# A change to a kernel

A Trainium2 kernel in raw Bass for eight cores. Each change is traced through the code before it is run; then its result is given, and at the end why.

## The inputs

From the reference program:

~~~python
kernel_name = 'mk_dlrm_tower_d1_rec_r8_9a5cf5'
~~~

The reference program's inputs, by name, type and shape, before any split over the cores:

~~~text
dense_ctx: float32 [512, 16]
ids: int32 [512, 48]
tbl_0: float32 [125000, 32]
tbl_1: float32 [1250, 32]
tbl_2: float32 [1000, 32]
tbl_3: float32 [1000, 32]
tbl_4: float32 [125000, 32]
tbl_5: float32 [1250, 32]
tbl_6: float32 [1250, 32]
tbl_7: float32 [1250, 32]
tbl_8: float32 [1250, 32]
tbl_9: float32 [12500, 32]
tbl_10: float32 [1000, 32]
tbl_11: float32 [1250, 32]
tbl_12: float32 [1250, 32]
tbl_13: float32 [1250, 32]
tbl_14: float32 [1000, 32]
tbl_15: float32 [12500, 32]
tbl_16: float32 [12500, 32]
tbl_17: float32 [125000, 32]
tbl_18: float32 [1000, 32]
tbl_19: float32 [12500, 32]
tbl_20: float32 [125000, 32]
tbl_21: float32 [125000, 32]
tbl_22: float32 [12500, 32]
tbl_23: float32 [1250, 32]
tbl_24: float32 [1000, 32]
tbl_25: float32 [1000, 32]
tbl_26: float32 [1000, 32]
tbl_27: float32 [12500, 32]
tbl_28: float32 [1000, 32]
tbl_29: float32 [12500, 32]
tbl_30: float32 [1250, 32]
tbl_31: float32 [125000, 32]
tbl_32: float32 [1250, 32]
tbl_33: float32 [12500, 32]
tbl_34: float32 [1250, 32]
tbl_35: float32 [1000, 32]
tbl_36: float32 [1250, 32]
tbl_37: float32 [12500, 32]
tbl_38: float32 [1250, 32]
tbl_39: float32 [1250, 32]
tbl_40: float32 [1000, 32]
tbl_41: float32 [1000, 32]
tbl_42: float32 [12500, 32]
tbl_43: float32 [1000, 32]
tbl_44: float32 [12500, 32]
tbl_45: float32 [1000, 32]
tbl_46: float32 [1250, 32]
tbl_47: float32 [1000, 32]
W_top1: float32 [208, 512]
b_top1: float32 [512]
W_top2: float32 [512, 256]
b_top2: float32 [256]
W_top3: float32 [256, 1]
L0_rec_W0: float32 [2304, 128]
L0_rec_b0: float32 [128]
L0_rec_W1: float32 [3072, 128]
L0_rec_b1: float32 [128]
~~~

## The kernel

This version passes the check below. Parts that the changes do not touch are left out, as marked.

~~~python
from collections import namedtuple
from contextlib import ExitStack
import numpy as np
import concourse.bass as bass
from concourse import mybir
F32 = mybir.dt.float32
F32R = mybir.dt.float32r
F16 = mybir.dt.float16
I32 = mybir.dt.int32
ALU = mybir.AluOpType
ACT = mybir.ActivationFunctionType
AX_X = mybir.AxisListType.X
CORES = 8
NF, K = 48, 32
BATCH = 512 // CORES
C0, HID = 128, 64
N = 512
TB = N // K
TILES = BATCH // TB
NB = 6
NG = 16
NJ1 = HID // NG
HALF = N // 2
N1, N2, ND = 512, 256, 16
M1, M2 = N1 // 128, N2 // 128
O_ROW = 64
LANES0 = O_ROW + NF
X0_ROWS = [slice(0, O_ROW), slice(O_ROW, LANES0)]
GATHERS0 = TB // 2
QUARTER = HALF // 2
FPG = 128 // TB
GATHERS = NF // FPG
IDS = GATHERS0 + (TILES - 1) * GATHERS
XLO = 64
XROWS = XLO + NF
COVER = [
# ... lines 37 to 54 left out
CH0, CH1 = sum(NI0), NB * NJ1
SEL_A1, SEL_A0, SEL_B = 0, NJ1, NJ1 + 2
NSEL = SEL_B + NB
W_LOTS = [[slice(0, NB), slice(NB, CH0)], [slice(NB * j, NB * (j + 1)) for j in range(NJ1)]]
B_PARTS = [(0, 3), (3, NB)]
WARM_UP = 11
Step = namedtuple("Step", "q layer tile j half D P F")
def make_steps():
    plan = [
        (0, 0, 0, 0, 2, 0, 4), (0, 0, 1, 0, 2, 0, 2), (0, 0, 0, 1, 0, 3, 3), (0, 0, 1, 1, 0, 2, 2),
        (1, 0, 0, 0, 0, 3, 3), (1, 0, 1, 0, 0, 3, 3), (1, 0, 0, 1, 0, 3, 3), (1, 0, 1, 1, 0, 3, 3),
    ]
    layer_1 = [
        [None, None, (1, 3, 2), (1, 3, 2)],
        [(1, 3, 2), (1, 3, 2), (2, 3, 1), (1, 3, 2)],
        [(0, 4, 2), (1, 4, 1), (2, 3, 1), (0, 4, 2)],
        [(0, 4, 2), (1, 4, 1), (2, 3, 1), (2, 2, 2)],
    ]
    layer_0 = [(1, 3, 2), (1, 2, 1)]
    for t, kinds in enumerate(layer_1):
        if t:
            plan += [(1, t, j, None, *kinds[j]) for j in range(2)]
        if t < TILES - 1:
            plan += [(0, t + 1, j, None, *layer_0[j]) for j in range(2)]
        plan += [(1, t, j, None, *kinds[j]) for j in range(2, NJ1)]
    return [Step(q, *p) for q, p in enumerate(plan)]
STEPS = make_steps()
for _s in STEPS:
    assert _s.F >= 1 and _s.D + _s.P + _s.F == (NB if _s.layer else NI0[_s.j])
assert not STEPS[0].P
D_MOST, P_MOST, F_MOST = 2, 4, 2
DEPTH = 3
CP_DEPTH = 2
GATHERS_FIRST = 2
GATHER_AFTER = (3, 5, 7, 7, 9, 10, 11, 12, 13, 15)
assert GATHERS_FIRST + len(GATHER_AFTER) == (TILES - 2) * GATHERS
SPLIT_LOTS = [[slice(lot.start, lot.stop - min(s.F for s in STEPS if (s.layer, s.j) == (layer, j)))
               for j, lot in enumerate(lots)] for layer, lots in enumerate(W_LOTS)]
def find(layer, tile, j, half=None):
    return next(s for s in STEPS if (s.layer, s.tile, s.j) == (layer, tile, j) and s.half in (None, half))
def before(kind, q):
    return sum({"D": s.D, "P": s.P, "F": s.F}[kind] for s in STEPS[:max(q, 0)])
def steps_with(kind, q):
    return sum({"D": s.D, "P": s.P}[kind] > 0 for s in STEPS[:max(q + 1, 0)])
def lots_of(count):
    return [slice(i, min(i + 2, count)) for i in range(0, count, 2)]
def product_lots(s):
    return lots_of(s.P) if s.P == P_MOST else [slice(0, s.P)]
def cols(s):
    return (0, N) if s.half is None else (s.half * HALF, HALF)
def closes(s):
    return s.j == (NJ1 - 1 if s.layer else len(NI0) - 1)
A_DEPTH = 3
RELU_AFTER = NJ1 - 2
MAKE = {s.q: (s.q - A_DEPTH, 0) for s in STEPS}
MAKE[find(0, 0, 1, 1).q] = (0, 2)
MAKE[find(1, 0, 0, 0).q] = (find(0, 0, 0, 1).q, 5)
MAKE[find(0, 1, 0).q] = (find(1, 0, 0, 1).q, 2)
MAKE[find(1, 0, 0, 1).q] = (find(1, 0, 0, 0).q, 5)
for _t in range(2, TILES):
    MAKE[find(0, _t, 0).q] = (find(1, _t - 1, 0).q, 4)
for _t in range(1, TILES):
    MAKE[find(1, _t, 0).q] = (find(1, _t - 1, NJ1 - 2).q, 5)
for _s in STEPS[A_DEPTH + 1:]:
    MAKE[_s.q] = max(MAKE[_s.q], MAKE[_s.q - 1])
SPLIT_X_AFTER = {2: find(1, 0, 2), 3: find(1, 1, 3)}
def pair_lanes():
    rows = np.full((2, CH0, 128), -1)
    done = set()
    for j in range(2):
        for i in range(NI0[j]):
            for big_f in range(len(COVER)):
                for lane, g in enumerate(COVER[big_f][j]):
                    f = NB * big_f + i
                    if (min(f, g), max(f, g)) in done:
                        continue
                    done.add((min(f, g), max(f, g)))
                    rows[0, NB * j + i, NG * big_f + lane] = f * NF + g
                    if f != g:
                        rows[1, NB * j + i, NG * big_f + lane] = g * NF + f
    assert len(done) == NF * (NF + 1) // 2
    return rows
def selections():
    a0 = np.zeros((128, 2, 128), np.float32)
    a1 = np.zeros((128, NJ1, 128), np.float32)
    b = np.zeros((128, NB, 128), np.float32)
    for lane in range(128):
        big_f, big_g = divmod(lane, NG)
        for j in range(2):
            g = COVER[big_f][j][big_g]
            a0[[g, XLO + g], j, lane] = 1
        for j in range(NJ1):
            a1[[NJ1 * big_g + j, HID + NJ1 * big_g + j], j, lane] = 1
        for i in range(NB):
            b[[NB * big_f + i, O_ROW + NB * big_f + i], i, lane] = 1
    return np.concatenate([a1, a0, b], axis=1).reshape(128, -1).astype(np.float16)
def tower_kernel(nc, tables, ids, select, w0_fg, w0_gf, w1, bias, dense_t, wt1, bt1, wt2, bt2, wt3, y):
    with ExitStack() as ctx:
        def sb(name, shape, dt):
            return ctx.enter_context(nc.sbuf_tensor(name, shape, dt))
        def bank(name):
            return ctx.enter_context(nc.psum_tensor(name, [128, N], F32))
        def sem(name):
            return ctx.enter_context(nc.semaphore(name))
        ids_and_bases = sb("ids_and_bases", [128, 2, IDS], I32)
        rows = sb("rows", [128, IDS], I32)
        x0 = sb("x0", [128, HALF], F32)
        gathered = sb("gathered", [128, TILES - 1, GATHERS * K], F32)
        gathered_parts = sb("gathered_parts", [128, TILES - 1, 2, GATHERS * K], F32R)
        x_dram = [nc.dram_tensor(f"x_{t}", (GATHERS, FPG, TB, K), F32, kind="Internal").ap() for t in range(TILES)]
        parts_dram = [nc.dram_tensor(f"x_parts_{t}", (2, GATHERS, FPG, TB, K), F32, kind="Internal").ap()
                      for t in range(TILES)]
        x_stack = sb("x_stack", [128, 2, N], F32R)
        k_stack = sb("k_stack", [128, N], F32R)
        sel = sb("sel", [128, SEL_B, 128], F32R)
        B = sb("B", [128, 2, NB, N], F32)
        c_p = sb("c_p", [128, CP_DEPTH, P_MOST * N], F32)
        c_f = sb("c_f", [128, DEPTH, F_MOST * N], F32)
        hi_p = sb("hi_p", [128, DEPTH, P_MOST * N], F32R)
        lo_p = sb("lo_p", [128, DEPTH, P_MOST * N], F32R)
        hi_d = sb("hi_d", [128, DEPTH, D_MOST * N], F32R)
        lo_d = sb("lo_d", [128, DEPTH, D_MOST * N], F32R)
        w_full = [sb("w0_full", [128, CH0, C0], F32), sb("w1_full", [128, CH1, C0], F32)]
        w_hi = [sb("w0_hi", [128, CH0, C0], F32R), sb("w1_hi", [128, CH1, C0], F32R)]
        w_lo = [sb("w0_lo", [128, CH0, C0], F32R), sb("w1_lo", [128, CH1, C0], F32R)]
        biases = sb("biases", [128, 2 + M1 + M2], F32)
        r0 = sb("r0", [128, N], F32)
        r1 = sb("r1", [128, N], F32)
        s0 = sb("s0", [128, BATCH], F32)
# ... lines 184 to 197 left out
        A = [bank(f"A_{i}") for i in range(A_DEPTH)]
        c_d = [bank("c_d_even"), bank("c_d_odd")]
# ... lines 200 to 204 left out
        def sums_of(s):
            c, n = cols(s)
            if s.layer and s.tile == TILES - 1:
                return [(z[:, 0:HALF], slice(half * HALF, (half + 1) * HALF)) for half, z in enumerate((z1[1], z0))]
            if s.layer:
                return [(z1[s.tile % 2][:, c:c + n], slice(0, n))]
            return [((z1[1] if s.half == 1 else z0)[:, c:c + n], slice(0, n))]
        def part(buffer, s, count, depth=DEPTH):
            n = cols(s)[1]
            return buffer[:, s.q % depth, 0:count * n].rearrange("p (c n) -> p c n", n=n)
# ... lines 215 to 220 left out
        dense_in = sem("dense_in")
# ... lines 222 to 227 left out
        gather_done = [sem(f"gather_done_{t}") for t in range(TILES)]
        x_hi = sem("x_hi")
        x_lo = sem("x_lo")
        x_raw_out = [sem(f"x_raw_out_{t}") for t in range(TILES)]
        x_out = [sem(f"x_out_{t}") for t in range(TILES)]
        x_in = [sem(f"x_in_{t}") for t in range(TILES)]
        B_in = [[sem(f"B_in_{t}_{p}") for p in range(len(B_PARTS))] for t in range(TILES)]
        zeroed = sem("zeroed")
        x0_zeroed = sem("x0_zeroed")
        sel_b0_ready = sem("sel_b0_ready")
# ... lines 238 to 241 left out
        A_ready = sem("A_ready")
        prod_d = sem("prod_d")
        prod_p = sem("prod_p")
        prod_f = sem("prod_f")
# ... lines 246 to 248 left out
        lo_p_ready = sem("lo_p_ready")
# ... lines 250 to 265 left out
        block = ctx.enter_context(nc.Block())
        def relus_before(tile, half=None):
            return (half or 0) if tile == 0 else tile + 1
        def wait_summed(eng, s):
            assert s.P or s.D
            if s.P:
                eng.wait_ge(used_p, steps_with("P", s.q))
            else:
                eng.wait_ge(used_d, steps_with("D", s.q))
        def wait_f_free(eng, s):
            if s.q >= DEPTH:
                eng.wait_ge(used_f, s.q - DEPTH + 1)
        def wait_d_free(eng, s):
            if steps_with("D", s.q - DEPTH):
                eng.wait_ge(used_d, steps_with("D", s.q - DEPTH))
        def wait_p_free(eng, s):
            if steps_with("P", s.q - DEPTH):
                eng.wait_ge(used_p, steps_with("P", s.q - DEPTH))
        @block.sync
        def _(sp):
            sp.dma_start(ids_and_bases[:], ids.rearrange("p (h i) -> p h i", h=2)).then_inc(ids_in, 16)
            sp.dma_start(sel_raw, select.rearrange("p (s l) -> p s l", s=NSEL)).then_inc(sel_in, 16)
            for j, lot in enumerate(W_LOTS[0]):
                sp.dma_start(w_full[0][:, lot, :], w0_fg[:, lot, :]).then_inc(w0_in[j], 16)
                sp.dma_start(gf_raw[:, lot, :], w0_gf[:, lot, :]).then_inc(w0_in[j], 16)
            sp.dma_start(biases[:, 0:2], bias).then_inc(bias_in, 16)
            for j, lot in enumerate(W_LOTS[1]):
                if j in (1, 2):
                    sp.wait_ge(x0_in[j - 1], 16 * (GATHERS0 // 2))
                sp.dma_start(w_full[1][:, lot, :], w1[:, lot, :]).then_inc(w1_in[j], 16)
            def send_x(t):
                sp.wait_ge(gather_done[t], 16 * GATHERS)
                sp.dma_start(x_dram[t].rearrange("j f b k -> (f b) j k"),
                             gathered[:, t - 1, :].rearrange("p (j k) -> p j k", k=K)).then_inc(x_raw_out[t], 16)
            def send_parts(t):
                sp.wait_ge(x_lo, t)
                sp.dma_start(parts_dram[t].rearrange("h j f b k -> (f b) (h j) k"),
                             gathered_parts[:, t - 1, :, :].rearrange("p h (j k) -> p (h j) k", k=K)
                             .bitcast(F32)).then_inc(x_out[t], 16)
            def load_stack(t):
                if t >= 3:
                    sp.wait_ge(A_ready, find(0, t - 2, 1).q + 1)
                sp.wait_ge(zeroed, 1)
                sp.wait_ge(x_out[t], 16)
                for h, row in enumerate((0, XLO)):
                    sp.dma_start(x_stack[row:row + NF, t % 2, :].bitcast(F32),
                                 parts_dram[t][h].rearrange("j f b k -> (j f) (b k)")).then_inc(x_in[t], 16)
            def load_B(t, p):
                lo, hi = B_PARTS[p]
                sp.wait_ge(x_raw_out[t], 16)
                if t >= 2:
                    sp.wait_ge(prod_f, find(1, t - 2, NJ1 - 1).q + 1)
                sp.dma_start(B[:, t % 2, lo:hi, :], x_dram[t].rearrange("j f b k -> (j f) (b k)")
                             .rearrange("(F o i) n -> F o i n", i=NB, o=1)[:, :, lo:hi, :]
                             .to_broadcast([NF // NB, NG, hi - lo, N])).then_inc(B_in[t][p], 16)
            def place(t):
                send_x(t)
                send_parts(t)
                load_B(t, 0)
                load_stack(t)
                load_B(t, 1)
            place(1)
            sp.dma_start(s0[0:ND, :], dense_t).then_inc(dense_in, 16)
            sp.dma_start(biases[:, 2:2 + M1], bt1).then_inc(mlp_in, 16)
            sp.dma_start(biases[:, 2 + M1:2 + M1 + M2], bt2).then_inc(mlp_in, 16)
            sp.dma_start(wt2_sb[:], wt2.rearrange("(c p) n -> p c n", p=128)).then_inc(mlp_in, 16)
            sp.dma_start(wt3_sb[:], wt3).then_inc(mlp_in, 16)
            for t in range(2, TILES):
                place(t)
            sp.wait_ge(used_f, find(0, TILES - 1, 1).q + 1)
            sp.dma_start(wt1_sb, wt1.rearrange("(c p) n -> p c n", p=128)).then_inc(mlp_in, 16)
            sp.wait_ge(y_ready, 1)
            sp.dma_start(y, y_sb[:]).then_inc(y_out, 16)
            sp.wait_ge(y_out, 16)
        @block.gpsimd
        def _(pool):
            pool.memset(x0_parts[0:O_ROW, :, :, QUARTER:].bitcast(F32), 0.0).then_inc(x0_zeroed, 1)
            pool.wait_ge(x0_zeroed, 1)
            pool.memset(x0_parts[O_ROW:, :, :, 0:QUARTER].bitcast(F32), 0.0).then_inc(x0_zeroed, 1)
            pool.wait_ge(x0_zeroed, 2)
            pool.wait_ge(ids_in, 16)
            pool.tensor_tensor(rows[:], ids_and_bases[:, 0, :], ids_and_bases[:, 1, :], ALU.add).then_inc(rows_ready, 1)
            pool.wait_ge(rows_ready, 1)
            for g in range(GATHERS0):
                pool.indirect_dma_start(x0[0:LANES0, g * K:(g + 1) * K], None, tables,
                                        bass.IndirectOffsetOnAxis(rows[0:LANES0, g:g + 1], 0)
                                        ).then_inc(x0_in[g // (GATHERS0 // 2)], 16)
            def gather(t, j):
                at = GATHERS0 + (t - 1) * GATHERS + j
                pool.indirect_dma_start(gathered[:, t - 1, j * K:(j + 1) * K], None, tables,
                                        bass.IndirectOffsetOnAxis(rows[:, at:at + 1], 0)
                                        ).then_inc(gather_done[t], 16)
            def lo_parts(s):
                wait_p_free(pool, s)
                for lot in lots_of(s.P):
                    pool.wait_ge(hi_p_ready, before("P", s.q) + lot.stop)
                    pool.tensor_tensor(part(lo_p, s, s.P)[:, lot, :], part(c_p, s, s.P, CP_DEPTH)[:, lot, :],
                                       part(hi_p, s, s.P)[:, lot, :].bitcast(F32),
                                       ALU.subtract).then_inc(lo_p_ready, lot.stop - lot.start)
            for j in range(GATHERS):
                gather(1, j)
            later = [(t, j) for t in range(2, TILES) for j in range(GATHERS)]
# ... lines 368 to 375 left out
        def _(act):
            act.wait_ge(sel_in, 16)
            act.activation(sel[:], sel_raw[:, 0:SEL_B], ACT.Copy).then_inc(sel_ready, 1)
            def hi_weights(layer, j):
                lot = SPLIT_LOTS[layer][j]
                if layer:
                    act.wait_ge(w1_in[j], 16)
                else:
                    act.wait_ge(w0_summed, j + 1)
                act.activation(w_hi[layer][:, lot, :], w_full[layer][:, lot, :],
                               ACT.Copy).then_inc(w_hi_ready[layer], 1)
            def x0_hi_part(half):
                act.wait_ge(x0_in[half], 16 * (GATHERS0 // 2))
                for e, rows_of in enumerate(X0_ROWS):
                    act.activation(x0_parts[rows_of, half, 0, e * QUARTER:(e + 1) * QUARTER],
                                   x0[rows_of, half * QUARTER:(half + 1) * QUARTER], ACT.Copy).then_inc(x0_hi, 1)
            def copy_b0(half):
                for pair in range(NB // 2):
                    n = half * (NB // 2) + pair
                    act.wait_ge(b0_psum, n + 1)
                    act.activation(B[:, 0, 2 * pair:2 * pair + 2, half * HALF:(half + 1) * HALF],
                                   b_banks[n % 3][:].rearrange("p (i n) -> p i n", i=2), ACT.Copy).then_inc(b0_ready, 1)
            def split_x(t):
                act.wait_ge(gather_done[t], 16 * GATHERS)
                act.activation(gathered_parts[:, t - 1, 0, :], gathered[:, t - 1, :], ACT.Copy).then_inc(x_hi, 1)
            def hi_parts_d(s):
                n = cols(s)[1]
                if s.D:
                    wait_d_free(act, s)
                for d in range(s.D):
                    g = before("D", s.q) + d
                    act.wait_ge(prod_d, g + 1)
                    act.activation(part(hi_d, s, s.D)[:, d, :], c_d[g % 2][:, 0:n], ACT.Copy).then_inc(hi_d_ready, 1)
            def hi_parts_p(s):
                if s.q == DEPTH:
                    act.wait_ge(A_ready, find(0, 0, 1, 1).q + 1)
                wait_p_free(act, s)
                for lot in lots_of(s.P):
                    made = next(made for made in product_lots(s) if made.stop >= lot.stop)
                    act.wait_ge(prod_p, before("P", s.q) + made.stop)
                    act.activation(part(hi_p, s, s.P)[:, lot, :], part(c_p, s, s.P, CP_DEPTH)[:, lot, :],
                                   ACT.Copy).then_inc(hi_p_ready, lot.stop - lot.start)
            def relu_0(t, half=None):
                last = find(0, t, len(NI0) - 1, half)
                c, n = cols(last)
                wait_summed(act, last)
                if t:
                    act.wait_ge(A_ready, find(1, t - 1, NJ1 - 1).q + 1)
                    act.wait_ge(sum0, t)
                    act.wait_ge(k_lo, relus_before(t))
                z = sums_of(last)[0][0]
                act.activation(k_stack[0:HID, c:c + n], z[0:HID], ACT.Relu, bias=biases[0:HID, 0:1])
                act.activation(r0[:, c:c + n], z, ACT.Relu, bias=biases[:, 0:1]).then_inc(relu0, 1)
            def relu_1(t, half=None):
                if half == 0:
                    act.wait_ge(half_summed, 1)
                else:
                    wait_summed(act, find(1, t, NJ1 - 1))
                if t:
                    act.wait_ge(sum1, t)
                sums, at = sums_of(find(1, t, NJ1 - 1))[half or 0]
                act.activation(r1[:, at], sums, ACT.Relu, bias=biases[:, 1:2]).then_inc(relu1, 1)
            hi_weights(0, 0)
            hi_weights(0, 1)
# ... lines 440 to 444 left out
            def after(s):
                if s == find(0, 0, 0, 0):
                    hi_weights(1, 1)
                    copy_b0(1)
                if s == find(0, 0, 1, 0):
                    hi_weights(1, 2)
                if s == find(0, 0, 0, 1):
                    relu_0(0, 0)
                if s == find(0, 0, 1, 1):
                    split_x(1)
                    hi_weights(1, 3)
                if s == find(1, 0, 0, 0):
                    relu_0(0, 1)
                if s.layer and s.j == 1 and s.tile:
                    relu_1(s.tile - 1)
            for s in STEPS:
                hi_parts_d(s)
                if s.P:
                    hi_parts_p(s)
                for t in SPLIT_X_AFTER:
                    if s == SPLIT_X_AFTER[t]:
                        split_x(t)
                if s.layer and s.j == RELU_AFTER and s.tile < TILES - 1:
                    relu_0(s.tile + 1)
                after(s)
            relu_1(TILES - 1, 0)
            relu_1(TILES - 1, 1)
            act.wait_ge(mlp_in, 16 * 5)
            for m in range(0, M1, 2):
                act.wait_ge(h1_psum, m + 1)
                act.activation(h1[:, m, :], h1_banks[m][:, 0:BATCH], ACT.Relu,
                               bias=biases[:, 2 + m:3 + m]).then_inc(h1_ready[0], 1)
            act.wait_ge(h2_psum, 1)
            act.activation(h2[:, 0, :], h2_banks[0][:, 0:BATCH], ACT.Relu,
                           bias=biases[:, 2 + M1:3 + M1]).then_inc(h2_ready[0], 1)
            act.wait_ge(y_psum, 1)
            act.activation(y_sb[:], y_bank[0:1, 0:BATCH], ACT.Copy).then_inc(y_ready, 1)
        @block.vector
        def _(dve):
            dve.memset(x_stack[32:64].bitcast(F32), 0.0).then_inc(zeroed, 1)
            dve.memset(s0[0:HID, :], 0.0).then_inc(zeroed, 1)
            def sum_w0(j):
                lot = W_LOTS[0][j]
                dve.wait_ge(w0_in[j], 16 * 2)
                dve.tensor_tensor(w_full[0][:, lot, :], w_full[0][:, lot, :], gf_raw[:, lot, :],
                                  ALU.add).then_inc(w0_summed, 1)
            def lo_weights(layer, j):
                lot = SPLIT_LOTS[layer][j]
                if not layer:
                    dve.wait_ge(w0_summed, j + 1)
                dve.wait_ge(w_hi_ready[layer], j + 1)
                dve.tensor_tensor(w_lo[layer][:, lot, :], w_full[layer][:, lot, :], w_hi[layer][:, lot, :].bitcast(F32),
                                  ALU.subtract).then_inc(w_lo_ready[layer], 1)
            def x0_lo_part(half):
                for e, rows_of in enumerate(X0_ROWS):
                    dve.wait_ge(x0_hi, 2 * half + e + 1)
                    here = slice(e * QUARTER, (e + 1) * QUARTER)
                    dve.tensor_tensor(x0_parts[rows_of, half, 1, here],
                                      x0[rows_of, half * QUARTER:(half + 1) * QUARTER],
                                      x0_parts[rows_of, half, 0, here].bitcast(F32), ALU.subtract).then_inc(x0_lo, 1)
            def split_x(t):
                dve.wait_ge(x_hi, t)
                dve.tensor_tensor(gathered_parts[:, t - 1, 1, :], gathered[:, t - 1, :],
                                  gathered_parts[:, t - 1, 0, :].bitcast(F32), ALU.subtract).then_inc(x_lo, 1)
            def wait_B(s, upto):
                if s.tile == 0:
                    dve.wait_ge(b0_ready, (s.half or 0) * (NB // 2) + (upto + 1) // 2 if s.layer == 0 else NB)
                    return
                for p, (lo, hi) in enumerate(B_PARTS):
                    if upto > lo:
                        dve.wait_ge(B_in[s.tile][p], 16)
            def products(s):
                c, n = cols(s)
                dve.wait_ge(A_ready, s.q + 1)
                a = A[s.q % A_DEPTH][:, 0:n]
                wide = a.rearrange("p (o n) -> p o n", o=1)
                for d in range(s.D):
                    g = before("D", s.q) + d
                    wait_B(s, s.P + d + 1)
                    if g >= 2:
                        dve.wait_ge(lo_d_ready, g - 1)
                    dve.tensor_tensor(c_d[g % 2][:, 0:n], B[:, s.tile % 2, s.P + d, c:c + n], a,
                                      ALU.mult).then_inc(prod_d, 1)
                if s.P:
                    wait_B(s, s.P)
                    if before("P", s.q - CP_DEPTH + 1):
                        dve.wait_ge(lo_p_ready, before("P", s.q - CP_DEPTH + 1))
                    for lot in product_lots(s):
                        count = lot.stop - lot.start
                        dve.tensor_tensor(part(c_p, s, s.P, CP_DEPTH)[:, lot, :], B[:, s.tile % 2, lot, c:c + n],
                                          wide.to_broadcast([128, count, n]), ALU.mult).then_inc(prod_p, count)
                if s.layer and s.j == RELU_AFTER + 1 and s.tile < TILES - 1:
                    split_k(s.tile + 1)
                wait_B(s, s.D + s.P + s.F)
                wait_f_free(dve, s)
                dve.tensor_tensor(part(c_f, s, s.F), B[:, s.tile % 2, s.D + s.P:s.D + s.P + s.F, c:c + n],
                                  wide.to_broadcast([128, s.F, n]), ALU.mult).then_inc(prod_f, 1)
            def lo_parts_d(s):
                n = cols(s)[1]
                if s.D:
                    wait_d_free(dve, s)
                for d in range(s.D):
                    g = before("D", s.q) + d
                    dve.wait_ge(hi_d_ready, g + 1)
                    dve.tensor_tensor(part(lo_d, s, s.D)[:, d, :], c_d[g % 2][:, 0:n],
                                      part(hi_d, s, s.D)[:, d, :].bitcast(F32), ALU.subtract).then_inc(lo_d_ready, 1)
            def split_k(t, half=None):
                c, n = cols(find(0, t, len(NI0) - 1, half))
                dve.wait_ge(relu0, relus_before(t, half) + 1)
                dve.tensor_tensor(k_stack[HID:, c:c + n], r0[0:HID, c:c + n], k_stack[0:HID, c:c + n].bitcast(F32),
                                  ALU.subtract).then_inc(k_lo, 1)
            def sum_0(t):
                dve.wait_ge(relu0, relus_before(t + 1))
                dve.tensor_reduce(s0[HID:, t * TB:(t + 1) * TB], r0[HID:, :].rearrange("p (b k) -> p b k", k=K),
                                  AX_X, ALU.add).then_inc(sum0, 1)
            def sum_1(t, half=None):
                first, n = (0, N) if half is None else (half * HALF, HALF)
                dve.wait_ge(relu1, t + (half or 0) + 1)
                dve.tensor_reduce(s1[:, t * TB + first // K:t * TB + (first + n) // K],
                                  r1[:, first:first + n].rearrange("p (b k) -> p b k", k=K),
                                  AX_X, ALU.add).then_inc(sum1, 1)
# ... lines 566 to 573 left out
            def after(s):
                if s == find(0, 0, 1, 1):
                    split_k(0, 0)
                    lo_weights(1, 2)
                    split_x(1)
                if s == find(1, 0, 1, 0):
                    split_k(0, 1)
                    lo_weights(1, 3)
                if s == find(1, 0, 1, 1):
                    sum_0(0)
                for t in SPLIT_X_AFTER:
                    if s == SPLIT_X_AFTER[t]:
                        split_x(t)
                if s.layer and s.j == 2 and s.tile:
                    sum_1(s.tile - 1)
                if s.layer and s.j == 0 and s.tile:
                    sum_0(s.tile)
# ... lines 591 to 609 left out
        def _(pe):
            def from_x0(out, which, half):
                matrix = sel[0:LANES0, which, :] if which < SEL_B else sel_b0[0:LANES0, which - SEL_B, :]
                for h in range(2):
                    last = pe.matmul(out, matrix, x0_parts[0:LANES0, half, h, :], start=h == 0, stop=h == 1)
                return last
            def make_A(s):
                if s.q >= A_DEPTH:
                    pe.wait_ge(prod_f, s.q - A_DEPTH + 1)
                out = A[s.q % A_DEPTH]
                c, n = cols(s)
                if s.layer:
                    pe.wait_ge(k_lo, relus_before(s.tile, s.half if s.tile == 0 and s.half is not None else 1) + 1)
                    pe.matmul(out[:, 0:n], sel[:, SEL_A1 + s.j, :], k_stack[:, c:c + n],
                              start=True, stop=True).then_inc(A_ready, 1)
                elif s.tile == 0:
                    pe.wait_ge(x0_lo, 2 * s.half + 2)
                    from_x0(out[:, 0:n], SEL_A0 + s.j, s.half).then_inc(A_ready, 1)
                else:
                    pe.wait_ge(x_in[s.tile], 2 * 16)
                    pe.matmul(out[:], sel[0:XROWS, SEL_A0 + s.j, :], x_stack[0:XROWS, s.tile % 2, :],
                              start=True, stop=True).then_inc(A_ready, 1)
            def make_b0(half, pairs):
                pe.wait_ge(x0_lo, 2 * half + 2)
                for pair in pairs:
                    n = half * (NB // 2) + pair
                    if n >= 3:
                        pe.wait_ge(b0_ready, n - 2)
                    for i in range(2):
                        last = from_x0(b_banks[n % 3][:, i * HALF:(i + 1) * HALF], SEL_B + 2 * pair + i, half)
                    last.then_inc(b0_psum, 1)
            def chunks(s, between):
# ... lines 642 to 644 left out
                def add(sums, weight, products, start=False, stop=False):
                    for z, at in sums:
                        last = pe.matmul(z, weight, products[:, at], start=start, stop=stop)
                    return last
                for sums in rounds:
                    used_up = sums is rounds[-1]
                    pe.wait_ge(prod_f, s.q + 1)
                    for f in range(s.F):
                        last = add(sums, w_of[:, NB * s.j + s.D + s.P + f, :], part(c_f, s, s.F)[:, f, :],
# ... lines 654 to 674 left out
            def h1_of_s0(m):
                pe.matmul(h1_banks[m][:, 0:BATCH], wt1_sb[:, 0, m * 128:(m + 1) * 128], s0[:], start=True, stop=False)
            def start_mlp():
                pe.wait_ge(sum0, TILES)
                pe.wait_ge(zeroed, 2)
                pe.wait_ge(dense_in, 16)
                pe.wait_ge(mlp_in, 16 * 5)
                pe.wait_ge(relu0, relus_before(TILES))
                pe.wait_ge(relu1, TILES - 1)
                pe.wait_ge(prod_f, len(STEPS) - 1)
                for m in range(M1 - 1):
                    h1_of_s0(m)
# ... lines 687 to 696 left out
            for s in STEPS:
                if s.layer == 0 and s.j == 0:
                    if s.tile:
                        pe.wait_ge(relu0, relus_before(s.tile))
                    elif s.half:
                        pe.wait_ge(b0_ready, NB)
                if s.layer and s.j == 0 and s.half != 1:
                    if s.tile == 0:
                        pe.wait_ge(b0_ready, NB)
                    if s.tile == 1:
                        pe.wait_ge(relu0, 2)
# ... lines 708 to 712 left out
                def between():
                    if (s.q, done[0]) == (0, 1):
                        make_b0(1, range(NB // 2))
                    if (s.q, done[0]) == (0, 2):
                        pe.wait_ge(b0_ready, NB // 2 + 1)
                        make_A(STEPS[2])
                    for target in STEPS:
                        if target.q >= A_DEPTH and MAKE[target.q] == (s.q, done[0]):
                            make_A(target)
                    done[0] += 1
# ... lines 723 to 728 left out
            for m in range(M1):
                pe.matmul(h1_banks[m][:, 0:BATCH], wt1_sb[:, 1, m * 128:(m + 1) * 128], s1[:], start=False,
                          stop=True).then_inc(h1_psum, 1)
            pe.wait_ge(lo_d_ready, before("D", len(STEPS)))
            pe.wait_ge(prod_f, len(STEPS))
            for c in range(M1):
                pe.wait_ge(h1_ready[c % 2], c // 2 + 1)
# ... lines 736 to 744 left out
def kernel(**inputs):
# ... lines 746 to 750 left out
    def by_lane(a):
        quarters = a[:TB].reshape(2, 2, GATHERS0 // 2, NF).transpose(1, 3, 0, 2).reshape(2, NF, GATHERS0)
        fill = O_ROW - NF
        first = np.concatenate([quarters[0], quarters[0, :fill], quarters[1], quarters[1, :fill]])
        rest = a[TB:].reshape(TILES - 1, TB, GATHERS, FPG).transpose(3, 1, 0, 2).reshape(128, -1)
        return np.concatenate([first, rest], axis=1)
    fg, gf = pair_lanes()
    w0 = np.asarray(inputs["L0_rec_W0"])
    w0 = np.concatenate([w0, np.zeros((1, C0), w0.dtype)])
    w1 = np.asarray(inputs["L0_rec_W1"]).reshape(128 // NG, NB, NG, NJ1, C0)
    wt1 = np.asarray(inputs["W_top1"])
    nz = HID + C0
    arrays = {
        "tables": np.concatenate(tables),
        "select": selections(),
        "w0_fg": w0[fg.T],
        "w0_gf": w0[gf.T],
        "w1": w1.transpose(0, 2, 3, 1, 4).reshape(128, CH1, C0),
        "bias": np.stack([np.asarray(inputs["L0_rec_b0"]), np.asarray(inputs["L0_rec_b1"])], axis=1),
        "wt1": np.concatenate([wt1[nz:], np.zeros((HID - ND, N1), wt1.dtype), wt1[:HID], wt1[HID:nz]]),
        "bt1": np.asarray(inputs["b_top1"]).reshape(M1, 128).T,
        "wt2": np.asarray(inputs["W_top2"]),
        "bt2": np.asarray(inputs["b_top2"]).reshape(M2, 128).T,
# ... lines 774 to 779 left out
    for core in range(CORES):
# ... lines 781 to 785 left out
    for name, a in {**arrays, **per_core[0]}.items():
        args[name] = nc.dram_tensor(name, a.shape, mybir.dt.from_np(a.dtype), kind="ExternalInput").ap()
    args["y"] = nc.dram_tensor("y", (BATCH, 1), F32, kind="ExternalOutput").ap().rearrange("b o -> o b")
# ... lines 789 to 792 left out
~~~

## The check

Each version is built for the chip and then run in the instruction-level simulator with its race detector on. The run must end, and the outputs must be finite and agree with the reference within bounds. A version can fail by a data race, a semaphore race, a deadlock, NaN or inf, wrong values, a read of memory that it has not written, or a refusal by the build. The simulator fills memory that was never written with NaN and refuses most reads of bytes that still belong to an earlier tile.

## Change 1, to the kernel above

~~~diff
--- before.py
+++ after.py
@@ -20,6 +20,7 @@
 NB = 6
 NG = 16
 NJ1 = HID // NG
+NFB = NF // NB
 HALF = N // 2
 N1, N2, ND = 512, 256, 16
 M1, M2 = N1 // 128, N2 // 128
@@ -71,12 +72,12 @@
         [(0, 4, 2), (1, 4, 1), (2, 3, 1), (2, 2, 2)],
     ]
     layer_0 = [(1, 3, 2), (1, 2, 1)]
-    for t, kinds in enumerate(layer_1):
-        if t:
-            plan += [(1, t, j, None, *kinds[j]) for j in range(2)]
+    plan += [(0, 1, j, None, *layer_0[j]) for j in range(2)]
+    plan += [(1, 0, j, None, *layer_1[0][j]) for j in range(2, NJ1)]
+    for t in range(1, TILES):
         if t < TILES - 1:
             plan += [(0, t + 1, j, None, *layer_0[j]) for j in range(2)]
-        plan += [(1, t, j, None, *kinds[j]) for j in range(2, NJ1)]
+        plan += [(1, t, j, None, *layer_1[t][j]) for j in range(NJ1)]
     return [Step(q, *p) for q, p in enumerate(plan)]
 STEPS = make_steps()
 for _s in STEPS:
@@ -84,9 +85,9 @@
 assert not STEPS[0].P
 D_MOST, P_MOST, F_MOST = 2, 4, 2
 DEPTH = 3
-CP_DEPTH = 2
+B_SLOTS = 3
 GATHERS_FIRST = 2
-GATHER_AFTER = (3, 5, 7, 7, 9, 10, 11, 12, 13, 15)
+GATHER_AFTER = (2, 3, 4, 5, 8, 9, 10, 11, 12, 13)
 assert GATHERS_FIRST + len(GATHER_AFTER) == (TILES - 2) * GATHERS
 SPLIT_LOTS = [[slice(lot.start, lot.stop - min(s.F for s in STEPS if (s.layer, s.j) == (layer, j)))
                for j, lot in enumerate(lots)] for layer, lots in enumerate(W_LOTS)]
@@ -105,19 +106,16 @@
 def closes(s):
     return s.j == (NJ1 - 1 if s.layer else len(NI0) - 1)
 A_DEPTH = 3
-RELU_AFTER = NJ1 - 2
 MAKE = {s.q: (s.q - A_DEPTH, 0) for s in STEPS}
 MAKE[find(0, 0, 1, 1).q] = (0, 2)
 MAKE[find(1, 0, 0, 0).q] = (find(0, 0, 0, 1).q, 5)
+MAKE[find(1, 0, 0, 1).q] = (find(1, 0, 0, 0).q, 5)
 MAKE[find(0, 1, 0).q] = (find(1, 0, 0, 1).q, 2)
-MAKE[find(1, 0, 0, 1).q] = (find(1, 0, 0, 0).q, 5)
-for _t in range(2, TILES):
-    MAKE[find(0, _t, 0).q] = (find(1, _t - 1, 0).q, 4)
-for _t in range(1, TILES):
-    MAKE[find(1, _t, 0).q] = (find(1, _t - 1, NJ1 - 2).q, 5)
 for _s in STEPS[A_DEPTH + 1:]:
     MAKE[_s.q] = max(MAKE[_s.q], MAKE[_s.q - 1])
-SPLIT_X_AFTER = {2: find(1, 0, 2), 3: find(1, 1, 3)}
+RELU_0_AFTER = {t: find(0, t, 1).q + 2 for t in range(1, TILES)}
+SPLIT_K_IN = {t: find(0, t, 1).q + 3 for t in range(1, TILES)}
+SPLIT_X_AFTER = {t: (find(1, 0, 1, 0) if t == 1 else STEPS[find(0, t, 0).q - 4]) for t in range(1, TILES)}
 def pair_lanes():
     rows = np.full((2, CH0, 128), -1)
     done = set()
@@ -129,9 +127,9 @@
                     if (min(f, g), max(f, g)) in done:
                         continue
                     done.add((min(f, g), max(f, g)))
-                    rows[0, NB * j + i, NG * big_f + lane] = f * NF + g
+                    rows[0, NB * j + i, NFB * lane + big_f] = f * NF + g
                     if f != g:
-                        rows[1, NB * j + i, NG * big_f + lane] = g * NF + f
+                        rows[1, NB * j + i, NFB * lane + big_f] = g * NF + f
     assert len(done) == NF * (NF + 1) // 2
     return rows
 def selections():
@@ -139,7 +137,7 @@
     a1 = np.zeros((128, NJ1, 128), np.float32)
     b = np.zeros((128, NB, 128), np.float32)
     for lane in range(128):
-        big_f, big_g = divmod(lane, NG)
+        big_g, big_f = divmod(lane, NFB)
         for j in range(2):
             g = COVER[big_f][j][big_g]
             a0[[g, XLO + g], j, lane] = 1
@@ -160,18 +158,17 @@
         rows = sb("rows", [128, IDS], I32)
         x0 = sb("x0", [128, HALF], F32)
         gathered = sb("gathered", [128, TILES - 1, GATHERS * K], F32)
-        gathered_parts = sb("gathered_parts", [128, TILES - 1, 2, GATHERS * K], F32R)
+        x_raw = sb("x_raw", [NF, N], F32)
         x_dram = [nc.dram_tensor(f"x_{t}", (GATHERS, FPG, TB, K), F32, kind="Internal").ap() for t in range(TILES)]
-        parts_dram = [nc.dram_tensor(f"x_parts_{t}", (2, GATHERS, FPG, TB, K), F32, kind="Internal").ap()
-                      for t in range(TILES)]
         x_stack = sb("x_stack", [128, 2, N], F32R)
-        k_stack = sb("k_stack", [128, N], F32R)
+        k_stack = sb("k_stack", [128, 2, N], F32R)
         sel = sb("sel", [128, SEL_B, 128], F32R)
-        B = sb("B", [128, 2, NB, N], F32)
-        c_p = sb("c_p", [128, CP_DEPTH, P_MOST * N], F32)
+        B = sb("B", [128, B_SLOTS, NB, N], F32)
+        at = (nc.sbuf_base + 31) // 32 * 32
+        c_p = sb("c_p", [128, DEPTH, P_MOST * N], F32)
+        lo_p = nc.alloc_sbuf_tensor_at("lo_p", [128, DEPTH, P_MOST * N], F32R, offset=at)
         c_f = sb("c_f", [128, DEPTH, F_MOST * N], F32)
         hi_p = sb("hi_p", [128, DEPTH, P_MOST * N], F32R)
-        lo_p = sb("lo_p", [128, DEPTH, P_MOST * N], F32R)
         hi_d = sb("hi_d", [128, DEPTH, D_MOST * N], F32R)
         lo_d = sb("lo_d", [128, DEPTH, D_MOST * N], F32R)
         w_full = [sb("w0_full", [128, CH0, C0], F32), sb("w1_full", [128, CH1, C0], F32)]
@@ -229,7 +226,6 @@
         x_hi = sem("x_hi")
         x_lo = sem("x_lo")
         x_raw_out = [sem(f"x_raw_out_{t}") for t in range(TILES)]
-        x_out = [sem(f"x_out_{t}") for t in range(TILES)]
         x_in = [sem(f"x_in_{t}") for t in range(TILES)]
         B_in = [[sem(f"B_in_{t}_{p}") for p in range(len(B_PARTS))] for t in range(TILES)]
         zeroed = sem("zeroed")
@@ -297,32 +293,22 @@
                 sp.wait_ge(gather_done[t], 16 * GATHERS)
                 sp.dma_start(x_dram[t].rearrange("j f b k -> (f b) j k"),
                              gathered[:, t - 1, :].rearrange("p (j k) -> p j k", k=K)).then_inc(x_raw_out[t], 16)
-            def send_parts(t):
-                sp.wait_ge(x_lo, t)
-                sp.dma_start(parts_dram[t].rearrange("h j f b k -> (f b) (h j) k"),
-                             gathered_parts[:, t - 1, :, :].rearrange("p h (j k) -> p (h j) k", k=K)
-                             .bitcast(F32)).then_inc(x_out[t], 16)
-            def load_stack(t):
-                if t >= 3:
-                    sp.wait_ge(A_ready, find(0, t - 2, 1).q + 1)
-                sp.wait_ge(zeroed, 1)
-                sp.wait_ge(x_out[t], 16)
-                for h, row in enumerate((0, XLO)):
-                    sp.dma_start(x_stack[row:row + NF, t % 2, :].bitcast(F32),
-                                 parts_dram[t][h].rearrange("j f b k -> (j f) (b k)")).then_inc(x_in[t], 16)
+            def load_raw(t):
+                sp.wait_ge(x_raw_out[t], 16)
+                if t >= 2:
+                    sp.wait_ge(x_lo, t - 1)
+                sp.dma_start(x_raw[:], x_dram[t].rearrange("j f b k -> (j f) (b k)")).then_inc(x_in[t], 16)
             def load_B(t, p):
                 lo, hi = B_PARTS[p]
-                sp.wait_ge(x_raw_out[t], 16)
-                if t >= 2:
-                    sp.wait_ge(prod_f, find(1, t - 2, NJ1 - 1).q + 1)
-                sp.dma_start(B[:, t % 2, lo:hi, :], x_dram[t].rearrange("j f b k -> (j f) (b k)")
-                             .rearrange("(F o i) n -> F o i n", i=NB, o=1)[:, :, lo:hi, :]
-                             .to_broadcast([NF // NB, NG, hi - lo, N])).then_inc(B_in[t][p], 16)
+                if t >= B_SLOTS:
+                    sp.wait_ge(prod_f, find(1, t - B_SLOTS, NJ1 - 1).q + 1)
+                sp.dma_start(B[:, t % B_SLOTS, lo:hi, :], x_dram[t].rearrange("j f b k -> (j f) (b k)")
+                             .rearrange("(o F i) n -> o F i n", i=NB, o=1)[:, :, lo:hi, :]
+                             .to_broadcast([NG, NFB, hi - lo, N])).then_inc(B_in[t][p], 16)
             def place(t):
                 send_x(t)
-                send_parts(t)
+                load_raw(t)
                 load_B(t, 0)
-                load_stack(t)
                 load_B(t, 1)
             place(1)
             sp.dma_start(s0[0:ND, :], dense_t).then_inc(dense_in, 16)
@@ -356,10 +342,9 @@
                                         bass.IndirectOffsetOnAxis(rows[:, at:at + 1], 0)
                                         ).then_inc(gather_done[t], 16)
             def lo_parts(s):
-                wait_p_free(pool, s)
                 for lot in lots_of(s.P):
                     pool.wait_ge(hi_p_ready, before("P", s.q) + lot.stop)
-                    pool.tensor_tensor(part(lo_p, s, s.P)[:, lot, :], part(c_p, s, s.P, CP_DEPTH)[:, lot, :],
+                    pool.tensor_tensor(part(lo_p, s, s.P)[:, lot, :], part(c_p, s, s.P)[:, lot, :],
                                        part(hi_p, s, s.P)[:, lot, :].bitcast(F32),
                                        ALU.subtract).then_inc(lo_p_ready, lot.stop - lot.start)
             for j in range(GATHERS):
@@ -396,8 +381,11 @@
                     act.activation(B[:, 0, 2 * pair:2 * pair + 2, half * HALF:(half + 1) * HALF],
                                    b_banks[n % 3][:].rearrange("p (i n) -> p i n", i=2), ACT.Copy).then_inc(b0_ready, 1)
             def split_x(t):
-                act.wait_ge(gather_done[t], 16 * GATHERS)
-                act.activation(gathered_parts[:, t - 1, 0, :], gathered[:, t - 1, :], ACT.Copy).then_inc(x_hi, 1)
+                act.wait_ge(x_in[t], 16)
+                act.wait_ge(zeroed, 1)
+                if t >= 3:
+                    act.wait_ge(A_ready, find(0, t - 2, 1).q + 1)
+                act.activation(x_stack[0:NF, t % 2, :], x_raw[:], ACT.Copy).then_inc(x_hi, 1)
             def hi_parts_d(s):
                 n = cols(s)[1]
                 if s.D:
@@ -413,18 +401,19 @@
                 for lot in lots_of(s.P):
                     made = next(made for made in product_lots(s) if made.stop >= lot.stop)
                     act.wait_ge(prod_p, before("P", s.q) + made.stop)
-                    act.activation(part(hi_p, s, s.P)[:, lot, :], part(c_p, s, s.P, CP_DEPTH)[:, lot, :],
+                    act.activation(part(hi_p, s, s.P)[:, lot, :], part(c_p, s, s.P)[:, lot, :],
                                    ACT.Copy).then_inc(hi_p_ready, lot.stop - lot.start)
             def relu_0(t, half=None):
                 last = find(0, t, len(NI0) - 1, half)
                 c, n = cols(last)
                 wait_summed(act, last)
+                if t >= 2:
+                    act.wait_ge(A_ready, find(1, t - 2, NJ1 - 1).q + 1)
                 if t:
-                    act.wait_ge(A_ready, find(1, t - 1, NJ1 - 1).q + 1)
                     act.wait_ge(sum0, t)
                     act.wait_ge(k_lo, relus_before(t))
                 z = sums_of(last)[0][0]
-                act.activation(k_stack[0:HID, c:c + n], z[0:HID], ACT.Relu, bias=biases[0:HID, 0:1])
+                act.activation(k_stack[0:HID, t % 2, c:c + n], z[0:HID], ACT.Relu, bias=biases[0:HID, 0:1])
                 act.activation(r0[:, c:c + n], z, ACT.Relu, bias=biases[:, 0:1]).then_inc(relu0, 1)
             def relu_1(t, half=None):
                 if half == 0:
@@ -451,7 +440,6 @@
                 if s == find(0, 0, 0, 1):
                     relu_0(0, 0)
                 if s == find(0, 0, 1, 1):
-                    split_x(1)
                     hi_weights(1, 3)
                 if s == find(1, 0, 0, 0):
                     relu_0(0, 1)
@@ -464,8 +452,9 @@
                 for t in SPLIT_X_AFTER:
                     if s == SPLIT_X_AFTER[t]:
                         split_x(t)
-                if s.layer and s.j == RELU_AFTER and s.tile < TILES - 1:
-                    relu_0(s.tile + 1)
+                for t in RELU_0_AFTER:
+                    if s.q == RELU_0_AFTER[t]:
+                        relu_0(t)
                 after(s)
             relu_1(TILES - 1, 0)
             relu_1(TILES - 1, 1)
@@ -504,8 +493,8 @@
                                       x0_parts[rows_of, half, 0, here].bitcast(F32), ALU.subtract).then_inc(x0_lo, 1)
             def split_x(t):
                 dve.wait_ge(x_hi, t)
-                dve.tensor_tensor(gathered_parts[:, t - 1, 1, :], gathered[:, t - 1, :],
-                                  gathered_parts[:, t - 1, 0, :].bitcast(F32), ALU.subtract).then_inc(x_lo, 1)
+                dve.tensor_tensor(x_stack[XLO:XROWS, t % 2, :], x_raw[:],
+                                  x_stack[0:NF, t % 2, :].bitcast(F32), ALU.subtract).then_inc(x_lo, 1)
             def wait_B(s, upto):
                 if s.tile == 0:
                     dve.wait_ge(b0_ready, (s.half or 0) * (NB // 2) + (upto + 1) // 2 if s.layer == 0 else NB)
@@ -523,21 +512,21 @@
                     wait_B(s, s.P + d + 1)
                     if g >= 2:
                         dve.wait_ge(lo_d_ready, g - 1)
-                    dve.tensor_tensor(c_d[g % 2][:, 0:n], B[:, s.tile % 2, s.P + d, c:c + n], a,
+                    dve.tensor_tensor(c_d[g % 2][:, 0:n], B[:, s.tile % B_SLOTS, s.P + d, c:c + n], a,
                                       ALU.mult).then_inc(prod_d, 1)
                 if s.P:
                     wait_B(s, s.P)
-                    if before("P", s.q - CP_DEPTH + 1):
-                        dve.wait_ge(lo_p_ready, before("P", s.q - CP_DEPTH + 1))
+                    wait_p_free(dve, s)
                     for lot in product_lots(s):
                         count = lot.stop - lot.start
-                        dve.tensor_tensor(part(c_p, s, s.P, CP_DEPTH)[:, lot, :], B[:, s.tile % 2, lot, c:c + n],
+                        dve.tensor_tensor(part(c_p, s, s.P)[:, lot, :], B[:, s.tile % B_SLOTS, lot, c:c + n],
                                           wide.to_broadcast([128, count, n]), ALU.mult).then_inc(prod_p, count)
-                if s.layer and s.j == RELU_AFTER + 1 and s.tile < TILES - 1:
-                    split_k(s.tile + 1)
+                for t in SPLIT_K_IN:
+                    if s.q == SPLIT_K_IN[t]:
+                        split_k(t)
                 wait_B(s, s.D + s.P + s.F)
                 wait_f_free(dve, s)
-                dve.tensor_tensor(part(c_f, s, s.F), B[:, s.tile % 2, s.D + s.P:s.D + s.P + s.F, c:c + n],
+                dve.tensor_tensor(part(c_f, s, s.F), B[:, s.tile % B_SLOTS, s.D + s.P:s.D + s.P + s.F, c:c + n],
                                   wide.to_broadcast([128, s.F, n]), ALU.mult).then_inc(prod_f, 1)
             def lo_parts_d(s):
                 n = cols(s)[1]
@@ -551,7 +540,8 @@
             def split_k(t, half=None):
                 c, n = cols(find(0, t, len(NI0) - 1, half))
                 dve.wait_ge(relu0, relus_before(t, half) + 1)
-                dve.tensor_tensor(k_stack[HID:, c:c + n], r0[0:HID, c:c + n], k_stack[0:HID, c:c + n].bitcast(F32),
+                dve.tensor_tensor(k_stack[HID:, t % 2, c:c + n], r0[0:HID, c:c + n],
+                                  k_stack[0:HID, t % 2, c:c + n].bitcast(F32),
                                   ALU.subtract).then_inc(k_lo, 1)
             def sum_0(t):
                 dve.wait_ge(relu0, relus_before(t + 1))
@@ -575,7 +565,6 @@
                 if s == find(0, 0, 1, 1):
                     split_k(0, 0)
                     lo_weights(1, 2)
-                    split_x(1)
                 if s == find(1, 0, 1, 0):
                     split_k(0, 1)
                     lo_weights(1, 3)
@@ -620,13 +609,13 @@
                 c, n = cols(s)
                 if s.layer:
                     pe.wait_ge(k_lo, relus_before(s.tile, s.half if s.tile == 0 and s.half is not None else 1) + 1)
-                    pe.matmul(out[:, 0:n], sel[:, SEL_A1 + s.j, :], k_stack[:, c:c + n],
+                    pe.matmul(out[:, 0:n], sel[:, SEL_A1 + s.j, :], k_stack[:, s.tile % 2, c:c + n],
                               start=True, stop=True).then_inc(A_ready, 1)
                 elif s.tile == 0:
                     pe.wait_ge(x0_lo, 2 * s.half + 2)
                     from_x0(out[:, 0:n], SEL_A0 + s.j, s.half).then_inc(A_ready, 1)
                 else:
-                    pe.wait_ge(x_in[s.tile], 2 * 16)
+                    pe.wait_ge(x_lo, s.tile)
                     pe.matmul(out[:], sel[0:XROWS, SEL_A0 + s.j, :], x_stack[0:XROWS, s.tile % 2, :],
                               start=True, stop=True).then_inc(A_ready, 1)
             def make_b0(half, pairs):
@@ -757,7 +746,7 @@
     fg, gf = pair_lanes()
     w0 = np.asarray(inputs["L0_rec_W0"])
     w0 = np.concatenate([w0, np.zeros((1, C0), w0.dtype)])
-    w1 = np.asarray(inputs["L0_rec_W1"]).reshape(128 // NG, NB, NG, NJ1, C0)
+    w1 = np.asarray(inputs["L0_rec_W1"]).reshape(NFB, NB, NG, NJ1, C0)
     wt1 = np.asarray(inputs["W_top1"])
     nz = HID + C0
     arrays = {
@@ -765,7 +754,7 @@
         "select": selections(),
         "w0_fg": w0[fg.T],
         "w0_gf": w0[gf.T],
-        "w1": w1.transpose(0, 2, 3, 1, 4).reshape(128, CH1, C0),
+        "w1": w1.transpose(2, 0, 3, 1, 4).reshape(128, CH1, C0),
         "bias": np.stack([np.asarray(inputs["L0_rec_b0"]), np.asarray(inputs["L0_rec_b1"])], axis=1),
         "wt1": np.concatenate([wt1[nz:], np.zeros((HID - ND, N1), wt1.dtype), wt1[:HID], wt1[HID:nz]]),
         "bt1": np.asarray(inputs["b_top1"]).reshape(M1, 128).T,
~~~

### Trace

1. The diff, hunk by hunk.
 - `NFB` = 8.
 - `make_steps`: a new order for q8 to q27.
 - `CP_DEPTH` goes, `B_SLOTS = 3` comes, and `GATHER_AFTER` changes.
 - MAKE overrides for later tiles go; `RELU_0_AFTER`, `SPLIT_K_IN` and `SPLIT_X_AFTER` are tables.
 - Lane order becomes big_g*8+big_f in `pair_lanes`, `selections`, `load_B` and `w1`.
 - SBUF: `gathered_parts` goes, `x_raw` comes, `k_stack` has 2 slots, B has 3, and `lo_p` is laid over `c_p` (3 slots).
 - SP: `send_parts` and `load_stack` go, `load_raw` comes; `load_B` loses its `x_raw_out` wait.
 - Pool: `lo_parts` loses `wait_p_free`.
 - ACT and DVE `split_x` write `x_stack`; `relu_0` and `split_k` use `t % 2`; `c_p` waits `wait_p_free`.
 - PE: `make_A` reads the k slot and waits `x_lo` in place of `x_in`.

2. New plan. q0-3 are layer 0 tile 0; q4-7 are (1,0,0/1) by halves; q8,9 = (0,1,*); q10,11 = (1,0,2/3); q12,13 = (0,2,*); q14-17 = (1,1,*); q18,19 = (0,3,*); q20-23 = (1,2,*); q24-27 = (1,3,*). That is 28 steps, each (layer, j) with the same kinds as before, so SPLIT_LOTS is unchanged. The tables give RELU_0_AFTER = 11, 15, 21; SPLIT_K_IN = 12, 16, 22; SPLIT_X_AFTER = q5, q8, q14.

3. Space. B adds 12288 bytes per partition, `x_raw` 2048 and `k_stack` 2048. `c_p` plus `lo_p` go from 16384 + 24576 to a shared 24576, saving 16384; `gathered_parts` saves 3*2*192*4 = 4608. The net is 4608 bytes less.

4. Does the `c_p`/`lo_p` overlay lose data? Base `at` is the SBUF base rounded to 32, taken just before `c_p` is allocated; both are [128, 3, 2048] of 4 bytes, and `part` gives both the same q % 3 slot. Pool writes a lot only after `pool.wait_ge(hi_p_ready, before("P", s.q) + lot.stop)`, so ACT has read exactly that lot. Pool reads and writes the same elements in one instruction. That the allocator puts `c_p` at `at` and permits an overlap cannot be confirmed from the printed lines.

5. Can DVE overwrite a slot that PE still reads? `wait_p_free(dve, s)` demands used_p for step q-3. At q3 and q4 the earlier steps q0 and q1 have P = 0, so the count is 0 and no earlier product used the slots. At q12 it covers q9; at q27, q24. The same count previously freed `lo_p` itself for Pool's writes, so it covers PE's reads of `lo_p`. Pool's dropped wait is inherited through prod_p and hi_p_ready. The removed `lo_p_ready` wait is covered too, since PE consumes `lo_p` before releasing it.

6. Views such as `gf_raw`, `sel_raw` and `x0_parts` are defined in left-out lines; whether one lies in `c_p` or `lo_p` is not shown. The first product writes to `c_p` are q2 in slot 2, q3 in slot 0 and q4 in slot 1, each behind `A_ready` >= q+1.

7. Does B's third slot get reloaded too soon? Tile 1 takes slot 1, tile 2 slot 2, tile 3 slot 0. Tile 3 waits `prod_f` >= find(1,0,3).q+1 = 12, the last product of tile 0; D and P products of q11 precede its F on DVE. `load_B` needs `x_raw_out[t]`: `load_raw(t)` waits for it earlier on the same SP stream, and that wait blocks the sequencer. Closed.

8. `x_raw` and `x_stack`. `load_raw(t)` for t >= 2 waits `x_lo` >= t-1; DVE's split is the last reader and itself waits `x_hi`. ACT writes rows 0:48 after `x_in` 16 and `zeroed` 1, so the memset of rows 32:64 cannot wipe them. DVE writes 64:112 with both inputs starting at partition 0, which meets the Trainium skill's VectorE page on equal input quadrants. Rows 48:64 remain zero. Slot 1 is rewritten for tile 3 after `A_ready` >= 10, that is after q9's matmul. PE's `x_lo` >= tile covers both halves.

9. Can the x chain deadlock? Tile 1 splits after q5; q8's A is made at (6,2), behind x_lo 1. Tile 2's gathers finish after Pool's q5; ACT meets x_in[2] after q8, and q12's A is made at (9,0). Tile 3's gathers end after Pool's q13, and ACT waits x_in[3] after q14's hi parts. On SP, `load_raw(3)` needs x_lo 2, given after q8, and stands before `load_B(3)`. A for q18 is made at (15,0). All run forward.

10. Does PE block on layer 1's A? q14's A falls at (11,0) and needs `k_lo` >= 3, from `split_k(1)` in DVE's q12, after its P products. Those need A of q12, made at (9,0), and used_p of q9. `relu_0(1)` comes on ACT after q11's hi parts and needs PE only up to q9. No cycle. For tile 2: q20's A at (17,0), k_lo 4, split_k(2) in q16, relu_0(2) after ACT q15, with sum_0(1) after q14. For tile 3: q24's A at (21,0), k_lo 5, split_k(3) in q22, whose A is made at (19,0); relu_0(3) after ACT q21 needs used_p of q19 and sum_0(2) after q20. Each is satisfied earlier.

11. Slot reuse in `k_stack`: relu_0(2) writes slot 0 after `A_ready` >= 12, covering q11; relu_0(3) writes slot 1 after 18, covering q17. relu_0(1) writes a fresh slot, so dropping its A_ready wait opens nothing there. r0 is a single buffer, still guarded by `sum0` >= t and `k_lo`.

12. PSUM z0: q12 waits relu0 >= 3 and q18 waits 4, so ACT's read precedes PE's overwrite. Tile 3's use of z0 at q24 needs its A, whose k_lo 5 follows relu_0(3). For z1, relu_1(0) comes after q15, before q20; relu_1(1) after q21, before q24. PE's matching relu1 wait may be in lines 708 to 712, left out.

13. D pairs: q16 and q22 have D = 2 after a D = 1 step, as in the former order, so the c_d alternation has the same counts: the second product waits for the lo part of the preceding step's D. DVE's main loop is left out.

14. Values: lane = 8*big_g + big_f in `selections`; `rows[..., NFB * lane + big_f]` agrees. `w1` as (8,6,16,4,C0) transposed (2,0,3,1,4) gives big_g, big_f, j, i. The `load_B` source is [16 copies, 8, 3, 512], matching 128 lanes. Consistent.

15. `wt1_sb` waits used_f >= 20 for q19, still the last layer-0 step. The last four steps keep their indices and kinds, so the MLP tail sees the same counts.

16. No fault was found. The riskiest access is DVE's `c_p` write over bytes that PE reads as `lo_p`, closed by `wait_p_free(dve, s)`. What remains is the overlay's allocation and the left-out views and loops. The forecast is a pass.

Verdict before the run: it passes the check (chance of passing: 80 in 100).

### Result

The version failed with a data race.

~~~text
RaceCondition: Single-core race (core 0)
WRITE(s0) without proper synchronization with prior op WRITE(s0) which is DVE instruction #2, but this WRITE is only synchronized with DVE instructions through #0. The current op is SDMA packets on HWDGE queue of SP (qSPDynamicHW) engines 0,1,2,3,4,5,6,7,8,9,10,11,12,13,14,15 (#15 on engine 0).
Prior Instruction I-558 : DVE Memset out=[dt.float32@s0_set:[[64, 64], [1, 64]]] mode=Const constant=0  update:S[zeroed]++1
Current Instruction I-72 :  SP DMACopy out=[dt.float32@s0_set:[[64, 16], [1, 64]]] in=[dt.float32@dense_t_set:[[64, 16], [1, 64]]] queue=qSPDynamicHW mode=Copy oob_is_err=True cce_op=AluOpType.bypass single_packet=False ant_dge_precooked=True  update:S[dense_in]+=16
~~~

## Trying a fix

The current op is SP's `sp.dma_start(s0[0:ND, :], dense_t)`, covering 16 partitions of `s0`; the prior write is DVE instruction #2, `dve.memset(s0[0:HID, :], 0.0)`, which brings `zeroed` to 2. If the DMA lands first, the memset wipes `dense_t`. Formerly `place(1)` ran `send_parts(1)`, whose wait for `x_lo` >= 1 stood behind both memsets in DVE order, so the DMA was ordered by accident. The change removed that wait, and `load_stack`'s `zeroed` wait. `load_raw(1)` waits only for `x_raw_out[1]`, since its `x_lo` wait starts at t = 2. PE's `zeroed` >= 2 and `dense_in` waits protect its read, not the order of the two writes. SP must wait for the second memset, hence count 2, directly before this DMA. `x_stack` needs nothing: ACT waits `zeroed` >= 1 before writing rows 32 to 47.

~~~diff
--- before.py
+++ after.py
@@ -312,4 +312,5 @@
                 load_B(t, 1)
             place(1)
+            sp.wait_ge(zeroed, 2)
             sp.dma_start(s0[0:ND, :], dense_t).then_inc(dense_in, 16)
             sp.dma_start(biases[:, 2:2 + M1], bt1).then_inc(mlp_in, 16)
~~~

Both increments of `zeroed` come from the two memsets at the head of DVE's stream, which wait for nothing, so SP cannot deadlock there and the DMA follows the whole memset. No space or other count changes. The remaining risk is a second fault that the first one hid: a left-out view or loop that also relied on the removed `x_lo` wait, or the `c_p` and `lo_p` overlay late in the run. A pass is more likely than not. Chance of passing: 80 in 100.

The patched version passed the check.

The run confirms that the wait removes the reported race and that no further fault shows in this check; the patched version was not run on a chip. The patch cures the fault: SP holds the `dense_t` load until both memsets are done. It keeps the whole change and gives up only an overlap of that load, and of later SP work, with the memsets. The same wait would also serve before `place(1)`.

## Why change 1 failed

The deciding rule comes from the Trainium skill's architecture overview: engines run independently and order only through semaphores. Before the change, a wait meant for the x parts also ordered this load.

The hazard is real on a chip too: a late memset would erase the dense inputs.

The trace in hindsight. Step 1 recorded that `send_parts` and `load_stack` go, but no step listed the waits that went with them and asked what later SP instructions had relied on them. Steps 7 to 9 followed SP only for B, `x_raw` and the deadlock question. Step 8 used `zeroed` 1 for `x_stack` and never asked about `zeroed` 2.

Step 15, "the MLP tail sees the same counts", did not show that the DMA into `s0` was still ordered. Step 16's "No fault was found" is a false conclusion, and its list of what remains leaves this race out. The lines that show it are all printed.

Step 13 is wrong that the `c_d` alternation has the same counts: q18 now has D = 1 where it had 0, and q20 has D = 0 where it had 1, so `before("D", q)` is one higher at q19 and q20. Step 1's "a new order for q8 to q27" overstates the change: only q12 to q15 and q18 to q21 hold different steps than before. Neither point bears on the race.

To carry over. When a change removes a wait from an engine's stream, check every later instruction on that engine, including unedited ones such as the `s0` load, for an ordering it inherited from that wait. Evaluate any replacement wait on its first trip, where a guard such as `if t >= 2` may skip it.
